# A change to a kernel

A Trainium2 kernel in raw Bass. Each change is traced through the code before it is run; then its result is given, and at the end why.

## The inputs

From the reference program:

~~~python
kernel_name = 'mk_seq_preln_d1_jaxref_r4_45c061'
~~~

The reference program's inputs, by name, type and shape:

~~~text
L0_attn_x: float32 [4, 512, 512]
L0_attn_Wq: float32 [512, 512]
L0_attn_Wk: float32 [512, 512]
L0_attn_Wv: float32 [512, 512]
L0_attn_Wo: float32 [512, 512]
L0_attn_Wg1: float32 [512, 32]
L0_attn_Wg2: float32 [32, 512]
L0_attn_norm_weight: float32 [512]
L0_ffn_gate_W_packed: int32 [4096, 256]
L0_ffn_gate_scales: float32 [4096, 16]
L0_ffn_up_W_packed: int32 [4096, 256]
L0_ffn_up_scales: float32 [4096, 16]
L0_ffn_down_W_packed: int32 [512, 2048]
L0_ffn_down_scales: float32 [512, 128]
~~~

## The kernel

This version passes the check below. Parts that the changes do not touch are left out, as marked.

~~~python
from contextlib import ExitStack
import numpy as np
import concourse.bass as bass
from concourse import mybir
from concourse.alu_op_type import AluOpType as ALU
ACT = mybir.ActivationFunctionType
F32 = mybir.dt.float32
F32R = mybir.dt.float32r
F16 = mybir.dt.float16
I32 = mybir.dt.int32
P = 128
BATCH, SEQ, EMBED = 4, 512, 512
HEADS, HD = 16, 32
MLP = 4096
KT = EMBED // P
CHUNKS = SEQ // P
TILES = BATCH * CHUNKS
QB = 4
BLK = 256
BLOCKS = MLP // BLK
UNITS = 3
PAIRS = 2 * BLOCKS
ROWS = TILES // 2
OPS = 7
A11, S1, A12, A22, S3, S2, S4 = range(OPS)
B11, B21, B22, T1, T2, T3, T4 = range(OPS)
C11, C22, C21, C12 = range(4)
LN_EPS, RMS_EPS = 1e-5, 1e-6
RSQRT_SEED = 1597463007.0
GATE, UP, DOWN = range(UNITS)
# ... lines 31 to 37 stand in the diff
    theta = np.power(f(10000.0), f(-2.0) * np.arange(half, dtype=f) / f(HD)).astype(f)
    ang = np.arange(SEQ, dtype=f)[:, None] * theta[None, :]
    cos, sin = np.cos(ang.astype(np.float64)), np.sin(ang.astype(np.float64))
    rot = np.stack([np.concatenate([cos, cos], 1), np.concatenate([-sin, sin], 1)], 0)
    rot = rot.reshape(2, CHUNKS, P, HD).transpose(2, 0, 1, 3).astype(f)
    lam = -(2.0 ** (-8.0 * (np.arange(HEADS) + 1.0) / HEADS)).astype(f).astype(np.float64)
    i = np.arange(P)
    diff = (i[None, :] - i[:, None]).astype(np.float64)
    mask = np.where(diff[None] >= 0, np.exp(lam[:, None, None] * np.maximum(diff[None], 0)), 0.0)
    mask = mask.reshape(KT, QB, P, P).transpose(2, 1, 0, 3).astype(f)
    decay_q = np.exp(lam[:, None] * (i[None, :] + 1.0)).reshape(KT, QB, P)
    decay_q = np.repeat(decay_q.transpose(1, 0, 2), HD, axis=0).astype(f)
    decay_k = np.exp(lam[None, :] * (P - 1.0 - i[:, None])).astype(f)
    lam_c = np.repeat(np.exp(lam * P).reshape(KT, QB).T, HD, axis=0).astype(f)
# ... lines 52 to 54 left out
def build(nc, x, wq, wk, wv, wo, wg1, wg2, norm_w, packed, scales,
          rot, mask, decay_q, decay_k, lam_c, ident, out):
    ctx = ExitStack()
    with ctx:
# ... lines 59 to 62 left out
        acc = sb("acc", [P, TILES, EMBED])
# ... lines 64 to 70 left out
        ln2 = sb("ln2", [P, TILES, 2])
        r1 = sb("r1", [P, TILES])
        nm1 = sb("nm1", [P, TILES])
        r2 = sb("r2", [P, TILES])
# ... lines 75 to 86 left out
        with ExitStack() as att:
            xn = sb("xn", [P, 512], F32, att)
            xth = sb("xth", [P, KT, P], F32R, att)
# ... lines 90 to 95 left out
            rb = sb("rb", [P, 2, 512], F32, att)
            qa = sb("qa", [P, 2, 512], F32, att)
            xtl = sb("xtl", [P, KT, P], F32R, att)
            kd = sb("kd", [P, 512], F32, att)
            g1s = sb("g1s", [P, KT, 4, HD], F32R, att)
            g2s = sb("g2s", [P, 512], F32R, att)
            g4 = sb("g4", [P, P], F32R, att)
            g4h = sb("g4h", [P, P], F32R, att)
            rotT = sb("rotT", [P, 2, CHUNKS, HD], F32, att)
            qr = sb("qr", [P, 2, 512], F32, att)
            dqT = sb("dqT", [P, KT, P], F32, att)
            qT = sb("qT", [P, KT, P], F32, att)
            kT = sb("kT", [P, KT, P], F32, att)
            maskT = sb("maskT", [P, QB, 512], F32, att)
            vs = sb("vs", [P, 2, 512], F32, att)
            qdT = sb("qdT", [P, KT, P], F32, att)
            st = sb("st", [P, KT, P], F32, att)
            pr = sb("pr", [P, QB, 512], F32, att)
            otl = sb("otl", [P, KT, P], F32R, att)
            nw = sb("nw", [P, KT], F32, att)
            dkT = sb("dkT", [P, HEADS], F32, att)
# ... lines 117 to 124 stand in the diff
        cxa = sb("cxa", [P, 512])
        cxb = sb("cxb", [P, 512])
        xoh1 = sb("xoh1", [P, OPS, 2, 512], F32R)
        xol1 = sb("xol1", [P, OPS, 2, 512], F32R)
        with ExitStack() as att_w:
            w_hi = [sb(f"w_hi{n}", [P, KT, 512], F32R, att_w) for n in range(3)]
            w_lo = [sb(f"w_lo{n}", [P, KT, 512], F32R, att_w) for n in range(3)]
            xst = sb("xst", [P, 2 * OPS * P], F32, att_w)
        xoh0 = sb("xoh0", [P, OPS, 2, 512], F32R)
        xol0 = sb("xol0", [P, OPS, 2, 512], F32R)
        xoh, xol = [xoh0, xoh1], [xol0, xol1]
        w_hi.append(wo_h)
        w_lo.append(wo_l)
        x_stage = [xst[:]] + 4 * [ws[:].rearrange("p a s m -> p (a s m)"), stg[:]]
        def x1_group(k):
            return X1_ORDER[k // 4], 2 * (k % 4), min(2, OPS - 2 * (k % 4)), x_stage[k // 4]
        bank = [ctx.enter_context(nc.psum_tensor(f"bank{n}", [P, 512], F32)) for n in range(8)]
        BQ, BK, BS, BV, BO = bank[0], bank[1], bank[2:6], bank[6], bank[7]
# ... lines 143 to 147 left out
        s_x = [sem(f"s_x{b}") for b in range(BATCH)]
# ... lines 149 to 153 left out
        s_g2 = sem("s_g2")
# ... lines 155 to 160 left out
        s_ghi = sem("s_ghi")
        s_glo = sem("s_glo")
# ... lines 163 to 165 left out
        s_ntl = sem("s_ntl")
# ... lines 167 to 170 left out
        xt_ps, xt_hi, xt_lo = sem("xt_ps"), sem("xt_hi"), sem("xt_lo")
        qk_ps, g1_ps, v_ps, gate_ps = sem("qk_ps"), sem("g1_ps"), sem("v_ps"), sem("gate_ps")
        g_hi, g_lo = sem("g_hi"), sem("g_lo")
        qk_silu = sem("qk_silu")
        v_sb, gate_tanh = sem("v_sb"), sem("gate_tanh")
        rope_a, rope_b, rope_c = sem("rope_a"), sem("rope_b"), sem("rope_c")
        kd_done = sem("kd_done")
# ... lines 178 to 198 left out
        NT = 11
        def batches(eng, body, passage):
            for b in range(BATCH):
                for c in range(CHUNKS - 2 * (b == BATCH - 1)):
                    body(b, c)
            passage()
        def near_end(b, c, ahead):
            return isinstance(b, int) and b * CHUNKS + c + ahead >= TILES
        def at_start(b, c):
            return isinstance(b, int) and b == 0 and c == 0
        def wait(eng, signal, count):
            if not isinstance(count, int) or count > 0:
                eng.wait_ge(signal, count)
        def kvs(b, c):
            return b * (CHUNKS - 1) + c
        block = ctx.enter_context(nc.Block())
        @block.sync
        def _(sp):
            xv = x.rearrange("b (c p) d -> p (b c) d", p=P)
            w_view = [w.rearrange("(k p) n -> p k n", p=P) for w in (wq, wk, wv, wo)]
            def load_x(b):
                sp.dma_start(acc[:, 4 * b:4 * b + 4, :], xv[:, 4 * b:4 * b + 4, :]
                             ).then_inc(s_x[b], 16)
            def load_w(n, slot):
                for h in range(2):
                    sp.dma_start(w_in[:, slot, 1024 * h:1024 * h + 1024]
                                 .rearrange("p (k n) -> p k n", k=2),
                                 w_view[n][:, 2 * h:2 * h + 2, :]).then_inc(s_w[n][h], 16)
            for t in range(2):
# ... lines 228 to 237 stand in the diff
            sp.wait_ge(s_wlo, 2)
            load_w(3, 0)
            sp.dma_start(dqT[:], decay_q).then_inc(s_tab, 16)
            sp.dma_start(dkT[:], decay_k).then_inc(s_tab, 16)
            sp.dma_start(lamT[:], lam_c).then_inc(s_tab, 16)
            sp.dma_start(maskT[:], mask.rearrange("p r g t -> p r (g t)")).then_inc(s_tab, 16)
            for b in range(2, BATCH):
                load_x(b)
            def load_unit(q, u):
                k = q * UNITS + u
                wait(sp, dq_bits, 5 * k)
                sp.dma_start(pk, packed[bass.ds(k, 1), :, :].rearrange("a p w -> p (a w)")
                             ).then_inc(s_pk, 16)
                wait(sp, dq_f, k)
                src = scales[bass.ds(k, 1), :, :].rearrange("a r w -> (a r) w")
                sp.dma_start(sc, src.unsqueeze(1).broadcast_to([8, 16, 512])
# ... lines 254 to 256 left out
            sp.wait_ge(x1t_ps, 4 * ROWS)
            with sp.Fori(1, BLOCKS) as q:
# ... lines 259 to 261 left out
            for t in range(TILES):
                sp.wait_ge(y_add, ROWS * (PAIRS - 2) + t + 1)
                sp.dma_start(ov[:, t, :], acc[:, t, :]).then_inc(s_out, 16)
            sp.wait_ge(s_out, 16 * TILES)
        @block.scalar
        def _(act):
            A = nc.scalar.activation
            act.dma_start(idt[:], ident).then_inc(s_id, 16)
            act.dma_start(g1_in, wg1.rearrange("(k p) n -> p k n", p=P)).then_inc(s_g1, 16)
            def weight_hi(n, slot, h):
                act.wait_ge(s_w[n][h], 16)
                A(w_hi[n][:, 2 * h:2 * h + 2, :],
                  w_in[:, slot, 1024 * h:1024 * h + 1024].rearrange("p (k n) -> p k n", k=2),
                  ACT.Copy).then_inc(s_whi, 1)
            def wo_hi():
                act.wait_ge(s_nw, 16)
                for h in range(2):
                    act.wait_ge(s_w[3][h], 16)
                for k in range(KT):
                    A(w_hi[3][:, k, :], w_in[:, 0, 512 * k:512 * k + 512], ACT.Copy,
                      scale=nw[:, k:k + 1]).then_inc(s_whi, 1)
            def norm1(t, ln):
                act.wait_ge(s_r1, ln)
                act.wait_ge(xt_ps, t)
                A(xn[:], acc[:, bass.ds(t, 1), :].rearrange("p a d -> p (a d)"), ACT.Identity,
                  bias=nm1[:, bass.ds(t, 1)], scale=r1[:, bass.ds(t, 1)]).then_inc(xn_done, 1)
            def xt_hi_(t):
                act.wait_ge(xt_ps, t + 1)
                if t == 1:
# ... lines 291 to 296 stand in the diff
                act.wait_ge(g1_ps, t + 1)
                act.wait_ge(gate_ps, t)
                A(g4h[96:128, :], BS[3][96:128, 0:P], ACT.Copy)
                A(g4[0:96, :], BS[3][0:96, 0:P], ACT.Copy).then_inc(g_hi, 1)
            def silu_qk(t):
                act.wait_ge(qk_ps, t + 1)
                if not (isinstance(t, int) and t == 0):
                    act.wait_ge(rope_c, t)
                A(qa[:, 0, :], BQ[:], ACT.Silu)
                A(qa[:, 1, :], BK[:], ACT.Silu).then_inc(qk_silu, 1)
            def v_copy(t, par):
                act.wait_ge(v_ps, t + 1)
                if not (isinstance(t, int) and t < 2):
                    act.wait_ge(o_ps, t - 1)
                A(vs[:, par, :], BV[:], ACT.Copy).then_inc(v_sb, 1)
            def tanh_gate(t):
                act.wait_ge(gate_ps, t + 1)
                act.wait_ge(xg_done, t)
                A(tg[:], BS[3][:], ACT.Tanh, scale=0.5).then_inc(gate_tanh, 1)
            def ot_copy(t):
                act.wait_ge(o_ps, t + 1)
                act.wait_ge(on_done, t)
                A(xg[:], BO[:], ACT.Copy).then_inc(oT_sb, 1)
            def square(t):
                act.wait_ge(xg_done, t + 1)
                act.wait_ge(ot_ps, t)
                A(sq[:], xg[:], ACT.Square).then_inc(sq_done, 1)
            def ot_hi_(t):
                act.wait_ge(ot_ps, t + 1)
                act.wait_ge(wo_ps, t)
                A(oth[:], BO[:].rearrange("p (k t) -> p k t", k=KT), ACT.Copy).then_inc(ot_hi, 1)
            def wide_hi(k, n, dst, piece):
                act.wait_ge(s_sum, 4 * n + 4)
                A(dst[:, piece, :, :], ws[:, piece, :, :], ACT.Copy).then_inc(dq_hi, 1)
            def down_hi(k, piece):
                act.wait_ge(dq_f, k + 1)
                A(wdh[:, piece, :].rearrange("p (s m) -> p s m", s=4), ws[:, piece, 0:4, :],
                  ACT.Copy).then_inc(dq_hi, 1)
            act.wait_ge(s_id, 16)
            A(tg[:, 0:1], idt[:, 0:1], ACT.Silu)
            weight_hi(0, 0, 0)
            norm1(0, 1)
            weight_hi(0, 0, 1)
            xt_hi_(0)
            weight_hi(1, 1, 0)
            weight_hi(1, 1, 1)
            norm1(1, 1)
            weight_hi(2, 2, 0)
# ... lines 345 to 360 stand in the diff
                act.wait_ge(x1t_ps, g + 1)
                A(xoh[p][:, op:op + n, :, P * j:P * j + P],
                  BX[g][:, 0:2 * n * P].rearrange("p (o a t) -> p o a t", o=n, a=2), ACT.Copy
                  ).then_inc(x1t_hi, 1)
            def qk_copies(t):
                act.wait_ge(qkt_ps, t + 1)
                act.wait_ge(score_ps, QB * t)
                A(qT[:], BS[0][:].rearrange("p (k t) -> p k t", k=KT), ACT.Copy).then_inc(qt_sb, 1)
                A(kT[:], BS[1][:].rearrange("p (k t) -> p k t", k=KT), ACT.Copy).then_inc(kt_sb, 1)
            def tile(b, c):
                t = CHUNKS * b + c
                if not at_start(b, c):
                    tanh_gate(t)
# ... lines 374 to 384 stand in the diff
                    wo_hi()
                ot_copy(t)
                square(t)
                if t == 1:
                    norm1(t + 3, 3)
                if t in UNIT_PARTS:
                    for piece in range(2):
                        if t == UNIT_PARTS[DOWN]:
                            down_hi(DOWN, piece)
                        else:
                            u = UNIT_PARTS.index(t)
                            wide_hi(u, u, wuh if u else wgh, piece)
            def copy(dst, src, signal):
                A(dst, src[:], ACT.Copy).then_inc(signal, 1)
            def gelu_of(n, src):
                A(hx[n][:], src[:], ACT.Gelu_apprx_tanh).then_inc(h_gelu[n], 1)
            def high_of(n, pair):
                act.wait_ge(h_prod[n], pair + 1)
                A(hh[n][:], hx[n][:], ACT.Copy).then_inc(h_hi[n], 1)
            def x1(first, last):
                for g in range(first, last + 1):
                    x1t_hi_(g)
            def passage():
# ... lines 408 to 411 left out
                gate_low(t)
# ... lines 413 to 460 left out
            def pair(q, p):
                P_ = 2 * q + p
                ready = isinstance(q, int) and q == 0
                last = isinstance(q, int) and q == BLOCKS - 1
# ... lines 465 to 517 left out
        def _(dve):
            V = nc.vector
            def newton(steps, v, n, r, base, scale, eps):
                vv, tt = nt_v[:, 0:n], nt_t[:, 0:n]
                k = [0]
                def done(ins):
                    k[0] += 1
                    ins.then_inc(steps, 1)
                    dve.wait_ge(steps, base + k[0])
                done(V.tensor_scalar(vv, v, scale, eps, ALU.mult, ALU.add))
                done(V.tensor_scalar(r.bitcast(I32), vv.bitcast(I32), -0.5, RSQRT_SEED,
                                     ALU.mult, ALU.add))
                for _ in range(3):
                    done(V.scalar_tensor_tensor(out=tt, in0=r, scalar=-0.5, in1=r,
                                                op0=ALU.mult, op1=ALU.mult))
                    done(V.tensor_tensor(tt, tt, vv, ALU.mult))
                    done(V.scalar_tensor_tensor(out=r, in0=tt, scalar=1.5, in1=r,
                                                op0=ALU.add, op1=ALU.mult))
                assert k[0] == NT
            def stats(first, last):
                for t in range(first, last):
                    V.bn_stats(bst1[:, t, :], acc[:, t, :]).then_inc(s_bn1, 1)
            def stats_r(first, last, turn):
                for t in range(first, last):
                    dve.wait_ge(s_bn1, t + 1)
                    V.bn_aggr(ln1[:, t, :], bst1[:, t, :]).then_inc(s_ln1, 1)
                dve.wait_ge(s_ln1, last)
                rows = slice(first, last)
                newton(s_ntl, ln1[:, rows, 1], last - first, r1[:, rows], NT * turn, 1.0, LN_EPS)
                for t in range(first, last, CHUNKS):
                    rows = slice(t, min(t + CHUNKS, last))
                    V.scalar_tensor_tensor(out=nm1[:, rows], in0=ln1[:, rows, 0], scalar=-1.0,
                                           in1=r1[:, rows], op0=ALU.mult, op1=ALU.mult
                                           ).then_inc(s_r1, 1)
            def weight_lo(n, slot, h):
                dve.wait_ge(s_whi, 2 * n + h + 1)
                V.tensor_tensor(w_lo[n][:, 2 * h:2 * h + 2, :],
                                w_in[:, slot, 1024 * h:1024 * h + 1024]
                                .rearrange("p (k n) -> p k n", k=2),
                                w_hi[n][:, 2 * h:2 * h + 2, :].bitcast(F32),
                                ALU.subtract).then_inc(s_wlo, 1)
            def wo_lo():
                dve.wait_ge(s_nw, 16)
                for k in range(KT):
                    dve.wait_ge(s_whi, 6 + k + 1)
                    V.scalar_tensor_tensor(out=w_lo[3][:, k, :],
                                           in0=w_in[:, 0, 512 * k:512 * k + 512],
                                           scalar=nw[:, k:k + 1], in1=w_hi[3][:, k, :].bitcast(F32),
                                           op0=ALU.mult, op1=ALU.subtract).then_inc(s_wlo, 1)
            def xt_lo_(t):
                dve.wait_ge(xt_hi, t + 1)
                if t == 1:
# ... lines 570 to 575 stand in the diff
                dve.wait_ge(g_hi, t + 1)
                V.tensor_tensor(g4[96:128, :], BS[3][96:128, 0:P], g4h[96:128, :].bitcast(F32),
                                ALU.subtract).then_inc(g_lo, 1)
            def gated(t):
                dve.wait_ge(ob_ps, t + 1)
                dve.wait_ge(gate_tanh, t + 1)
                dve.wait_ge(on_done, t)
                V.scalar_tensor_tensor(out=xg[:], in0=tg[:], scalar=1.0, in1=BS[2][:],
                                       op0=ALU.add, op1=ALU.mult).then_inc(xg_done, 1)
            def normed(t):
                dve.wait_ge(sq_done, t + 1)
                V.tensor_reduce(ms[:], sq[:].rearrange("p (h d) -> p h d", d=HD),
                                mybir.AxisListType.X, ALU.add).then_inc(ms_done, 1)
                dve.wait_ge(ms_done, t + 1)
                newton(s_nt, ms[:], HEADS, rr[:], NT * t, 1.0 / HD, 4 * RMS_EPS)
                V.tensor_tensor(sq[:].rearrange("p (h d) -> p h d", d=HD),
                                xg[:].rearrange("p (h d) -> p h d", d=HD),
                                rr[:].unsqueeze(2).broadcast_to([P, HEADS, HD]),
                                ALU.mult).then_inc(on_done, 1)
            def ot_lo_(t):
                dve.wait_ge(ot_hi, t + 1)
                V.tensor_tensor(otl[:], BO[:].rearrange("p (k t) -> p k t", k=KT),
                                oth[:].bitcast(F32), ALU.subtract).then_inc(ot_lo, 1)
            def add_x1(t):
                dve.wait_ge(wo_ps, t + 1)
                row = acc[:, bass.ds(t, 1), :].rearrange("p a d -> p (a d)")
# ... lines 602 to 621 left out
                V.tensor_tensor(nib, nib, pk, ALU.bitwise_or).then_inc(dq_bits, 1)
            def unit_scale(k):
                dve.wait_ge(dq_bits, 5 * k + 5)
                dve.wait_ge(s_sc, 16 * k + 16)
                wait(dve, dq_lo, 2 * k)
                V.scalar_tensor_tensor(out=ws[:, :, 0:4, :].rearrange("p a s m -> p a (s m)"),
                                       in0=nib.bitcast(F16).rearrange("p (w a) -> p a w", a=2),
                                       scalar=16384.0,
                                       in1=sc.unsqueeze(1).broadcast_to([P, 2, 512]),
                                       op0=ALU.mult, op1=ALU.mult).then_inc(dq_f, 1)
            def stats2(n):
                first, last = LN2_ROWS[n], LN2_ROWS[n + 1]
                rows = slice(first, last)
                dve.wait_ge(bst_done, last)
# ... lines 636 to 642 stand in the diff
                                       ).then_inc(s_r2, 1)
            def rope_of(b, c, t, ct):
                flat = "p a (h d) -> p (a h) d"
                dve.wait_ge(qk_silu, t + 1)
                dve.wait_ge(qkt_ps, t)
                if b is not None:
                    dve.wait_ge(kd_done, kvs(b, min(c + 1, CHUNKS - 1)))
                V.tensor_tensor(qr[:].rearrange(flat, d=HD), qa[:].rearrange(flat, d=HD),
                                rotT[:, 0, ct, :].unsqueeze(1).broadcast_to([P, 2 * HEADS, HD]),
                                ALU.mult).then_inc(rope_a, 1)
            V.memset(st[:], 0.0).then_inc(s_st0, 1)
            dve.wait_ge(s_xt0, 32)
            stats(0, 2)
            stats_r(0, 2, 0)
            weight_lo(0, 0, 0)
            xt_lo_(0)
            weight_lo(0, 0, 1)
            weight_lo(1, 1, 0)
            weight_lo(1, 1, 1)
            weight_lo(2, 2, 0)
            dve.wait_ge(s_ghi, 1)
# ... lines 664 to 682 stand in the diff
                dve.wait_ge(o_ps, t)
                V.tensor_tensor(qdT[:], BS[0][:].rearrange("p (k t) -> p k t", k=KT), dqT[:],
                                ALU.mult).then_inc(qd_sb, 1)
            def masked(t):
                for r in range(QB):
                    dve.wait_ge(score_ps, QB * t + r + 1)
                    V.tensor_tensor(pr[:, r, :], BS[r][:], maskT[:, r, :],
                                    ALU.mult).then_inc(prob_sb, 1)
            def state(b, c, src):
                dve.wait_ge(kv_ps, kvs(b, c) + 1)
                if c:
                    dve.wait_ge(st_scaled, b * (CHUNKS - 2) + c)
                else:
                    dve.wait_ge(inter_ps, b * (CHUNKS - 1))
                for r in range(QB):
                    rows, cols = slice(32 * r, 32 * r + 32), slice(32 * r, 32 * r + 32)
                    kv = src[rows, :].rearrange("p (g n) -> p g n", g=KT)[:, :, cols]
                    if c:
                        ins = V.tensor_tensor(st[rows, :, cols], st[rows, :, cols], kv, ALU.add)
                    else:
                        ins = V.tensor_copy(st[rows, :, cols], kv)
                ins.then_inc(st_done, 1)
            def x1t_lo_(g):
                i, op, n, _ = x1_group(g)
                p, j = i // 4, i % 4
                dve.wait_ge(x1t_hi, g + 1)
                if g == 2:
                    dve.wait_ge(x1t_ps, 4)
                if g == 19:
                    dve.wait_ge(wo_ps, TILES)
                part = (slice(None), slice(op, op + n), slice(None), slice(P * j, P * j + P))
                V.tensor_tensor(xol[p][part],
                                BX[g][:, 0:2 * n * P].rearrange("p (o a t) -> p o a t", o=n, a=2),
                                xoh[p][part].bitcast(F32), ALU.subtract).then_inc(x1t_lo, 1)
            def tile(b, c):
                t = CHUNKS * b + c
# ... lines 719 to 731 stand in the diff
                    add_x1(t - 1)
                if at_start(b, c):
                    wo_lo()
                if t == 1:
                    stats_r(4, 8, 2)
# ... lines 737 to 751 stand in the diff
                    stats2(1)
                if t in UNIT_BITS:
                    unit_bits(UNIT_BITS.index(t))
                if t in UNIT_SCALE:
                    unit_scale(UNIT_SCALE.index(t))
                gated(t)
                if c < CHUNKS - 1:
                    state(b, c, BV)
            def add_y(pair, rows, j):
                dve.wait_ge(y_ps, ROWS * pair + j + 1)
                row = acc[:, ROWS * rows + j, :]
                V.tensor_tensor(row, row, BY[j % 2][:], ALU.add).then_inc(y_add, 1)
            def add_y_last(j):
                dve.wait_ge(y_ps, ROWS * (PAIRS - 1) + j + 1)
                row = acc[:, ROWS + j, :]
# ... lines 767 to 772 left out
            def low_of(n, pair):
                dve.wait_ge(h_hi[n], pair + 1)
                V.tensor_tensor(hl[n][:], hx[n][:], hh[n][:].bitcast(F32), ALU.subtract
# ... lines 776 to 788 left out
            def x1(first, last):
                for g in range(first, last + 1):
                    x1t_lo_(g)
            def passage():
# ... lines 793 to 795 left out
                gate_low(t)
                ot_lo_(s - 1)
                rope_of(BATCH - 1, s % CHUNKS, t, t % CHUNKS)
# ... lines 799 to 806 left out
                state(BATCH - 1, s % CHUNKS, BS[0])
# ... lines 808 to 845 left out
            def pair(q, p):
                P_ = 2 * q + p
                ready = isinstance(q, int) and q == 0
                last = isinstance(q, int) and q == BLOCKS - 1
# ... lines 850 to 907 left out
        def _(pool):
            def rope_b_(t, c):
# ... lines 910 to 912 left out
                for s in range(2):
                    ins = nc.gpsimd.tensor_tensor(
                        rb[:].rearrange(half, s=2, d=HD // 2)[:, :, s, :],
                        qa[:].rearrange(half, s=2, d=HD // 2)[:, :, 1 - s, :],
                        rotT[:, 1, c, 16 * s:16 * s + 16].unsqueeze(1)
                        .broadcast_to([P, 2 * HEADS, HD // 2]), ALU.mult)
# ... lines 919 to 921 left out
                nc.gpsimd.tensor_tensor(qr[:], qr[:], rb[:], ALU.add).then_inc(rope_c, 1)
            def decay_k_(b, c, t):
                pool.wait_ge(rope_c, t + 1)
                pool.wait_ge(kv_ps, kvs(b, c))
                nc.gpsimd.tensor_tensor(kd[:].rearrange("p (h d) -> p h d", d=HD),
                                        qr[:, 1, :].rearrange("p (h d) -> p h d", d=HD),
                                        dkT[:].unsqueeze(2).broadcast_to([P, HEADS, HD]),
                                        ALU.mult).then_inc(kd_done, 1)
            def scaled(b, c):
                pool.wait_ge(inter_ps, kvs(b, c))
                pool.wait_ge(st_done, kvs(b, c))
                nc.gpsimd.tensor_tensor(st[:], st[:], lamT[:].unsqueeze(2)
                                        .broadcast_to([P, KT, P]), ALU.mult
# ... lines 935 to 937 left out
            def unit_sums(k, n):
                pool.wait_ge(dq_f, k + 1)
                n4 = 4 * n
                nc.gpsimd.tensor_tensor(part(S3), part(A11), part(S1), ALU.subtract
# ... lines 942 to 945 left out
                nc.gpsimd.tensor_tensor(part(S2), part(S1), part(A11), ALU.subtract
                                        ).then_inc(s_sum, 1)
                pool.wait_ge(s_sum, n4 + 3)
                nc.gpsimd.tensor_tensor(part(S4), part(A12), part(S2), ALU.subtract
                                        ).then_inc(s_sum, 1)
            def wide_lo(k, hi, lo):
                for piece in range(2):
                    pool.wait_ge(dq_hi, 2 * k + piece + 1)
                    nc.gpsimd.tensor_tensor(lo[:, piece, :, :], ws[:, piece, :, :],
                                            hi[:, piece, :, :].bitcast(F32), ALU.subtract
                                            ).then_inc(dq_lo, 1)
            def down_lo(k):
                for piece in range(2):
                    pool.wait_ge(dq_hi, 2 * k + piece + 1)
                    nc.gpsimd.tensor_tensor(wdl[:, piece, :].rearrange("p (s m) -> p s m", s=4),
                                            ws[:, piece, 0:4, :],
                                            wdh[:, piece, :].bitcast(F32)
# ... lines 963 to 969 stand in the diff
            def x1_sums(n):
                i, src = X1_ORDER[n], x_stage[n]
                p, j = i // 4, i % 4
                ta, tb = ROWS * p + j, ROWS * p + 4 + j
                def x(op):
                    return src[:, 256 * op:256 * op + 256]
                def half(t, h):
                    return acc[:, t, 256 * h:256 * h + 256].rearrange("p (m n) -> p n m", n=2)
                if n:
                    pool.wait_ge(dq_lo, 2 * UNITS)
                if n >= 3:
                    pool.wait_ge(x1t_ps, 4 * n - 4)
                pool.wait_ge(s_r2, (1, 1, 1, 1, 2, 3, 3, 4)[i])
                for t, h, op in ((ta, 0, B11), (ta, 1, B21), (tb, 0, T4), (tb, 1, B22)):
                    nc.gpsimd.tensor_scalar(x(op).rearrange("p (n m) -> p n m", n=2), half(t, h),
                                            r2[:, t:t + 1], nm2[:, t:t + 1], ALU.mult, ALU.add
# ... lines 986 to 988 left out
                nc.gpsimd.tensor_tensor(x(T1), x(T4), x(B11), ALU.subtract).then_inc(xs_done, 1)
                nc.gpsimd.tensor_tensor(x(T3), x(B22), x(T4), ALU.subtract).then_inc(xs_done, 1)
                pool.wait_ge(xs_done, done + 1)
                nc.gpsimd.tensor_tensor(x(T2), x(B22), x(T1), ALU.subtract).then_inc(xs_done, 1)
                pool.wait_ge(xs_done, done + 3)
                nc.gpsimd.tensor_tensor(x(T4), x(B21), x(T2), ALU.subtract).then_inc(xs_done, 1)
            def tile(b, c):
                t = CHUNKS * b + c
                rope_b_(t + 1, (c + 1) % CHUNKS)
                if c == CHUNKS - 1:
                    decay_k_(b + 1, 0, t + 1)
                if 1 <= c < CHUNKS - 1:
                    scaled(b, c)
                if c + 1 < CHUNKS - 1:
                    decay_k_(b, c + 1, t + 1)
                if t in UNIT_SCALE[:2]:
                    unit_sums(UNIT_SCALE.index(t), UNIT_SCALE.index(t))
                if t == UNIT_PARTS[GATE]:
                    wide_lo(GATE, wgh, wgl)
                if t == UNIT_PARTS[UP]:
                    wide_lo(UP, wuh, wul)
                if t == UNIT_PARTS[DOWN]:
# ... lines 1011 to 1013 left out
            def passage():
                rope_b_(TILES - 1, CHUNKS - 1)
                scaled(BATCH - 1, CHUNKS - 2)
# ... lines 1017 to 1019 left out
            def pair(q, p):
                ready = isinstance(q, int) and q == 0
                last = isinstance(q, int) and q == BLOCKS - 1
# ... lines 1023 to 1032 left out
        def _(pe):
            def split3(dst, ws, xs, start, stop):
                (w_h, w_l), (x_h, x_l) = ws, xs
                pe.matmul(dst, w_h, x_h, start=start, stop=False)
                pe.matmul(dst, w_h, x_l, start=False, stop=False)
                return pe.matmul(dst, w_l, x_h, start=False, stop=stop)
            def project(dst, n, halves=None, x=(xth, xtl)):
                for k in range(KT):
                    if halves and k in (0, 2):
                        pe.wait_ge(halves[0], halves[1] + k // 2)
                    ins = split3(dst[:], (x[0][:, k, :], x[1][:, k, :]),
                                 (w_hi[n][:, k, :], w_lo[n][:, k, :]), k == 0, k == KT - 1)
                return ins
            def transposes(dst, src):
                for k in range(KT):
                    ins = pe.transpose(dst[:, P * k:P * k + P], src[:, P * k:P * k + P], idt[:])
                return ins
# ... lines 1050 to 1055 stand in the diff
                transposes(BV, xn).then_inc(xt_ps, 1)
            def qk_transpose(t):
                pe.wait_ge(rope_c, t + 1)
                transposes(BS[0], qr[:, 0, :])
                transposes(BS[1], qr[:, 1, :]).then_inc(qkt_ps, 1)
            def q_ready(t):
                pe.wait_ge(xt_hi, t + 1)
                pe.wait_ge(xt_lo, t + 1)
                pe.wait_ge(qk_silu, t)
            def q_part(k, x=(xth, xtl)):
                split3(BQ[:], (x[0][:, k, :], x[1][:, k, :]), (w_hi[0][:, k, :], w_lo[0][:, k, :]),
                       k == 0, k == KT - 1)
            def x_of(t):
                return (oth, otl) if t == 1 else (xth, xtl)
            def k_project(t):
                pe.wait_ge(qk_silu, t)
                if not (isinstance(t, int) and t < 3):
                    pe.wait_ge(x1_done, t - 2)
                first = isinstance(t, int) and t == 0
                project(BK, 1, (s_wlo, 3) if first else None, x_of(t)).then_inc(qk_ps, 1)
# ... lines 1076 to 1084 left out
            def v_project(t):
                first = isinstance(t, int) and t == 0
                project(BV, 2, (s_wlo, 5) if first else None, x_of(t)).then_inc(v_ps, 1)
            def gate2(t):
                pe.wait_ge(g_lo, t + 1)
                pe.wait_ge(prob_sb, QB * t)
                pe.matmul(BS[3][:], g4[:], g2s[:], start=True, stop=True).then_inc(gate_ps, 1)
            def o_transpose(t):
                pe.wait_ge(on_done, t + 1)
                transposes(BO, sq).then_inc(ot_ps, 1)
            def o_ready(t):
                pe.wait_ge(ot_lo, t + 1)
                if not (isinstance(t, int) and t == 0):
# ... lines 1098 to 1109 left out
            def inter():
                for g in range(KT):
                    ins = pe.matmul(BO[:, P * g:P * g + P], st[:, g, :], qdT[:, g, :],
                                    start=(g == 0), stop=False, skip_group_check=True)
                ins.then_inc(inter_ps, 1)
            def intra(t, c):
                pe.wait_ge(prob_sb, QB * t + QB)
                for g in range(KT):
                    for r in range(QB):
                        h = QB * g + r
                        ins = pe.matmul(BO[HD * r:HD * r + HD, P * g:P * g + P],
                                        vs[:, c % 2, HD * h:HD * h + HD],
                                        pr[:, r, P * g:P * g + P],
# ... lines 1123 to 1136 left out
            def x1(first, last):
                for g in range(first, last + 1):
# ... lines 1139 to 1149 left out
                    w_h, w_l = w[0][:, a, slot, :], w[1][:, a, slot, :]
                    x_h, x_l = xoh[p][:, op, a, :], xol[p][:, op, a, :]
                    pe.matmul(dst[:], w_h, x_h, start=start and a == 0, stop=False,
                              skip_group_check=True)
                    pe.matmul(dst[:], w_h, x_l, start=False, stop=False, skip_group_check=True)
                    ins = pe.matmul(dst[:], w_l, x_h, start=False, stop=a == 1,
                                    skip_group_check=True)
                ins.then_inc(signal, 1)
            def gate(dst, slot, p, op, start):
                product(dst, (wgh, wgl), slot, p, op, start, g_ps)
            def up(dst, slot, p, op, start):
                product(dst, (wuh, wul), slot, p, op, start, u_ps)
            def cleared(n):
                for _ in range(n):
# ... lines 1164 to 1170 stand in the diff
            for _ in range(2):
                pe.matmul(cleared_bank[:], st[:, 0, :], st[:].rearrange("p k t -> p (k t)"),
                          start=True, stop=True)
            pe.wait_ge(s_wlo, 1)
            q_ready(0)
            for k in range(KT):
                if k == 2:
                    pe.wait_ge(s_wlo, 2)
                q_part(k)
            k_project(0)
            x_transpose(1)
# ... lines 1182 to 1200 stand in the diff
                v_project(t + 1)
                if not at_start(b, c):
                    o_transpose(t - 1)
                pe.wait_ge(qt_sb, t + 1)
                pe.wait_ge(kt_sb, t + 1)
                pe.wait_ge(qd_sb, t + 1)
                if not at_start(b, c):
                    pe.wait_ge(xg_done, t)
# ... lines 1209 to 1215 stand in the diff
                        q_part(k)
                else:
                    pe.wait_ge(qk_silu, t + 2)
                    if t == 1:
                        pe.wait_ge(s_wlo, 10)
                    o_ready(t - 1)
                    for k in range(KT):
                        o_part(k, BK)
                if c:
                    pe.wait_ge(st_done, kvs(b, c))
# ... lines 1226 to 1232 stand in the diff
                    gate2(1)
                    o_back(0)
                    return
                if c < CHUNKS - 1:
                    o_back(t)
                q_ready(t + 2)
                for k in range(KT):
                    if c == CHUNKS - 1 and k == 2:
                        o_back(t)
                    q_part(k)
                gate2(t + 1)
            def passage():
                s, t, b = TILES - 2, TILES - 1, BATCH - 1
                c = t % CHUNKS
                qk_transpose(s)
# ... lines 1248 to 1263 left out
                pe.wait_ge(v_sb, t + 1)
# ... lines 1265 to 1267 left out
                gate2(t)
# ... lines 1269 to 1280 left out
                qk_transpose(t)
# ... lines 1282 to 1358 left out
            def pair(q, p):
                P_ = 2 * q + p
                ready = isinstance(q, int) and q == 0
                def rows(*js):
# ... lines 1363 to 1399 left out
                rows(0)
                pe.wait_ge(g_copy, 3 * P_ + 3)
                gate(GA, A22, p, T4, False)
                rows(1)
                pe.wait_ge(g_sum, 3 * P_ + 2)
                gate(GC, S4, p, B22, False)
                rows(2, 3)
# ... lines 1407 to 1410 left out
                rows(4)
                wait(pe, h_prod[C11], P_)
                up(UB, A12, p, B21, True)
                rows(5)
                pe.wait_ge(u_copy, 3 * P_ + 1)
                up(UA, S2, p, T2, False)
                rows(6)
                wait(pe, h_prod[C12], P_)
                up(UC, S1, p, T1, True)
                rows(7)
# ... lines 1421 to 1449 left out
def lay_out(inputs):
# ... lines 1451 to 1456 left out
    return {
        "x": inputs["L0_attn_x"], "wq": inputs["L0_attn_Wq"], "wk": inputs["L0_attn_Wk"],
        "wv": inputs["L0_attn_Wv"], "wo": inputs["L0_attn_Wo"], "wg1": inputs["L0_attn_Wg1"],
        "wg2": inputs["L0_attn_Wg2"], "norm_w": inputs["L0_attn_norm_weight"].reshape(KT, P).T,
# ... lines 1461 to 1476 left out
~~~

## The check

Each version is built for the chip and then run in the instruction-level simulator with its race detector on. The run must end, and the outputs must be finite and agree with the reference within bounds. A version can fail by a data race, a semaphore race, a deadlock, NaN or inf, wrong values, a read of memory that it has not written, or a refusal by the build. The simulator fills memory that was never written with NaN and refuses most reads of bytes that still belong to an earlier tile.

## Change 1, to the kernel above

~~~diff
--- before.py
+++ after.py
@@ -31,7 +31,7 @@
 LN2_ROWS = (0, 8, 13, 15, 16)
 X1_ORDER = (2, 0, 1, 3, 4, 5, 6, 7)
 X1_BANKS = (0, 6, 1, 0, 6, 1, 0, 6, 1, 0, 6, 1, 0, 6, 1, 0, 5, 2, 5, 2, 5, 7, 5, 7, 5, 7, 5, 7, 5, 7, 5, 6)
-UNIT_BITS, UNIT_SCALE, UNIT_PARTS = (3, 6, 9), (5, 7, 10), (6, 8, 11)
+UNIT_BITS, UNIT_SCALE, UNIT_PARTS = (5, 7, 9), (6, 8, 10), (7, 9, 11)
 def shape_constants():
     f = np.float32
     half = HD // 2
@@ -117,8 +117,8 @@
             lamT = sb("lamT", [P, KT], F32, att)
             ms = sb("ms", [P, HEADS], F32, att)
             rr = sb("rr", [P, HEADS], F32, att)
-            g1_in = rb[:, 1, 0:KT * HD].rearrange("p (k d) -> p k d", k=KT)
-            g2_in = rb[:, 0, :]
+            g1_in = pr[:, 1, 0:KT * HD].rearrange("p (k d) -> p k d", k=KT)
+            g2_in = pr[:, 0, :]
         hx = [sb(f"hx{n}", [P, 512]) for n in range(4)]
         hh = [sb(f"hh{n}", [P, 512], F32R) for n in range(4)]
         hl = [sb(f"hl{n}", [P, 512], F32R) for n in range(4)]
@@ -228,10 +228,10 @@
                 sp.dma_start(acc[:, t, :], xv[:, t, :]).then_inc(s_xt0, 16)
             load_w(0, 0)
             load_w(1, 1)
+            sp.dma_start(g2_in, wg2.unsqueeze(0).broadcast_to([4, HD, 512])).then_inc(s_g2, 16)
+            sp.dma_start(acc[:, 2:CHUNKS, :], xv[:, 2:CHUNKS, :]).then_inc(s_x[0], 16)
             load_w(2, 2)
-            sp.dma_start(g2_in, wg2.unsqueeze(0).broadcast_to([4, HD, 512])).then_inc(s_g2, 16)
             sp.dma_start(rotT[:], rot).then_inc(s_rot, 16)
-            sp.dma_start(acc[:, 2:CHUNKS, :], xv[:, 2:CHUNKS, :]).then_inc(s_x[0], 16)
             load_x(1)
             sp.dma_start(nw[:], norm_w).then_inc(s_nw, 16)
             sp.wait_ge(s_whi, 2)
@@ -291,6 +291,11 @@
                     A(oth[:], BO[:].rearrange("p (k t) -> p k t", k=KT), ACT.Copy
                       ).then_inc(xt_hi, 1)
                     return
+                if t == 2:
+                    act.wait_ge(v_ps, 1)
+                    A(xth[:], BO[:].rearrange("p (k t) -> p k t", k=KT), ACT.Copy
+                      ).then_inc(xt_hi, 1)
+                    return
                 act.wait_ge(v_ps, t)
                 A(xth[:], BV[:].rearrange("p (k t) -> p k t", k=KT), ACT.Copy).then_inc(xt_hi, 1)
             def gate_low(t):
@@ -345,16 +350,15 @@
             act.wait_ge(s_g1, 16)
             A(g1s[:], g1_in.unsqueeze(2).broadcast_to([P, KT, 4, HD]), ACT.Copy).then_inc(s_ghi, 1)
             weight_hi(2, 2, 1)
+            act.wait_ge(s_g2, 16)
+            A(g2s[:], g2_in, ACT.Copy).then_inc(s_ghi, 1)
             xt_hi_(1)
             silu_qk(0)
             gate_low(0)
-            act.wait_ge(s_g2, 16)
-            A(g2s[:], g2_in, ACT.Copy).then_inc(s_ghi, 1)
+            norm1(2, 2)
             v_copy(0, 0)
             tanh_gate(0)
-            norm1(2, 2)
             silu_qk(1)
-            gate_low(1)
             def x1t_hi_(g):
                 i, op, n, _ = x1_group(g)
                 p, j = i // 4, i % 4
@@ -374,11 +378,13 @@
                 qk_copies(t)
                 if not at_start(b, c):
                     silu_qk(t + 1)
-                    gate_low(t + 1)
+                gate_low(t + 1)
+                if at_start(b, c):
+                    xt_hi_(2)
                 v_copy(t + 1, (c + 1) % 2)
                 if not at_start(b, c):
                     ot_hi_(t - 1)
-                xt_hi_(t + 2)
+                    xt_hi_(t + 2)
                 if not near_end(b, c, 3) and t != 1:
                     norm1(t + 3, 2 if t == 0 else 3 if t < 5 else 4 if t < 9 else 5)
                 if t == 0:
@@ -570,6 +576,10 @@
                     V.tensor_tensor(otl[:], BO[:].rearrange("p (k t) -> p k t", k=KT),
                                     oth[:].bitcast(F32), ALU.subtract).then_inc(xt_lo, 1)
                     return
+                if t == 2:
+                    V.tensor_tensor(xtl[:], BO[:].rearrange("p (k t) -> p k t", k=KT),
+                                    xth[:].bitcast(F32), ALU.subtract).then_inc(xt_lo, 1)
+                    return
                 V.tensor_tensor(xtl[:], BV[:].rearrange("p (k t) -> p k t", k=KT),
                                 xth[:].bitcast(F32), ALU.subtract).then_inc(xt_lo, 1)
             def gate_low(t):
@@ -636,7 +646,7 @@
                 for t in range(first, last):
                     V.bn_aggr(ln2[:, t, :], bst1[:, t, :]).then_inc(ln2_done, 1)
                 dve.wait_ge(ln2_done, last)
-                newton(s_ntl, ln2[:, rows, 1], last - first, r2[:, rows], NT * (5 + n), 1.0,
+                newton(s_ntl, ln2[:, rows, 1], last - first, r2[:, rows], NT * (4 + n), 1.0,
                        LN_EPS)
                 V.scalar_tensor_tensor(out=nm2[:, rows], in0=ln2[:, rows, 0], scalar=-1.0,
                                        in1=r2[:, rows], op0=ALU.mult, op1=ALU.mult
@@ -664,19 +674,18 @@
             V.tensor_tensor(g1s[:, :, 2, :], g1_in, g1s[:, :, 2, :].bitcast(F32),
                             ALU.subtract).then_inc(s_glo, 1)
             weight_lo(2, 2, 1)
+            dve.wait_ge(s_ghi, 2)
+            V.tensor_tensor(g2s[32:64, :], g2_in[32:64, :], g2s[32:64, :].bitcast(F32),
+                            ALU.subtract).then_inc(s_glo, 1)
             dve.wait_ge(s_x[0], 16)
             stats(2, 4)
             stats_r(2, 4, 1)
             xt_lo_(1)
             gate_low(0)
-            dve.wait_ge(s_ghi, 2)
-            V.tensor_tensor(g2s[32:64, :], g2_in[32:64, :], g2s[32:64, :].bitcast(F32),
-                            ALU.subtract).then_inc(s_glo, 1)
             dve.wait_ge(s_rot, 16)
             rope_of(None, 0, 0, 0)
             dve.wait_ge(s_x[1], 16)
             stats(4, 8)
-            gate_low(1)
             dve.wait_ge(s_tab, 16 * 4)
             def decayed_q(t):
                 dve.wait_ge(qt_sb, t + 1)
@@ -719,13 +728,12 @@
                 if not at_start(b, c):
                     normed(t - 1)
                 decayed_q(t)
-                if not at_start(b, c):
-                    gate_low(t + 1)
+                gate_low(t + 1)
+                if at_start(b, c):
+                    xt_lo_(2)
                 rope_of(b, c, t + 1, (c + 1) % CHUNKS)
                 if not at_start(b, c):
                     ot_lo_(t - 1)
-                else:
-                    xt_lo_(2)
                 masked(t)
                 if not at_start(b, c):
                     xt_lo_(t + 2)
@@ -737,15 +745,11 @@
                 if t == 2:
                     dve.wait_ge(s_x[2], 16)
                     stats(8, 12)
+                if t == 3:
+                    dve.wait_ge(s_x[3], 16)
+                    stats(12, 16)
                 if t == 4:
-                    stats_r(8, 12, 3)
-                if t == 5:
-                    dve.wait_ge(s_x[3], 16)
-                    stats(12, 14)
-                if t == 7:
-                    stats(14, 16)
-                if t == 8:
-                    stats_r(12, 16, 4)
+                    stats_r(8, 16, 3)
                 if t == 11:
                     stats2(0)
                 if t == 13:
@@ -963,7 +967,6 @@
                                             .rearrange("p (s m) -> p s m", s=4), ALU.subtract
                                             ).then_inc(dq_lo, 1)
             pool.wait_ge(s_rot, 16)
-            pool.wait_ge(s_glo, 2)
             rope_b_(0, 0)
             pool.wait_ge(s_tab, 16 * 4)
             decay_k_(0, 0, 0)
@@ -1050,6 +1053,10 @@
             def x_transpose(t):
                 pe.wait_ge(xn_done, t + 1)
                 if isinstance(t, int) and t == 1:
+                    transposes(BO, xn).then_inc(xt_ps, 1)
+                    return
+                if isinstance(t, int) and t == 2:
+                    pe.wait_ge(xt_lo, 2)
                     transposes(BO, xn).then_inc(xt_ps, 1)
                     return
                 pe.wait_ge(v_sb, t)
@@ -1164,7 +1171,7 @@
                     pe.matmul(BV[:], st[:, 0, :], st[:].rearrange("p k t -> p (k t)"),
                               start=True, stop=True)
             pe.wait_ge(s_st0, 1)
-            cleared(4)
+            cleared(6)
             pe.wait_ge(s_id, 16)
             x_transpose(0)
             cleared_bank = BO
@@ -1182,19 +1189,21 @@
             pe.wait_ge(s_glo, 1)
             gate1(0)
             v_project(0)
-            pe.wait_ge(s_glo, 2)
-            gate2(0)
             q_ready(1)
             for k in range(KT):
                 q_part(k, x_of(1))
+            pe.wait_ge(s_glo, 2)
+            gate2(0)
             def tile(b, c):
                 t = CHUNKS * b + c
                 if not at_start(b, c):
                     qk_transpose(t)
                 k_project(t + 1)
+                if at_start(b, c):
+                    x_transpose(2)
+                    qk_transpose(t)
                 gate1(t + 1)
                 if at_start(b, c):
-                    qk_transpose(t)
                     pe.wait_ge(v_sb, 1)
                 else:
                     pe.wait_ge(st_done, kvs(b, c))
@@ -1209,7 +1218,8 @@
                 pe.wait_ge(g_lo, t + 2)
                 for g in range(KT):
                     scores(g)
-                x_transpose(t + 2)
+                if not at_start(b, c):
+                    x_transpose(t + 2)
                 if at_start(b, c):
                     q_ready(2)
                     for k in range(KT):
@@ -1226,7 +1236,7 @@
                     inter()
                 intra(t, c)
                 if c < CHUNKS - 1:
-                    pe.wait_ge(v_sb, t + 1)
+                    pe.wait_ge(v_sb, t + 2)
                     pe.wait_ge(xt_lo, t + 3)
                     kv_product(b, c, BV)
                 if at_start(b, c):
~~~

### Trace

1. The hunks in order.
- Unit schedule: BITS (5,7,9), SCALE (6,8,10), PARTS (7,9,11).
- `g1_in`, `g2_in` move from `rb` to `pr[:, 1, 0:128]`, `pr[:, 0, :]`.
- sync: the `s_g2` and `s_x[0]` loads move ahead of `load_w(2, 2)`.
- scalar `xt_hi_`: a t == 2 case reads BO and waits `v_ps` 1.
- scalar prologue: the g2s copy and `norm1(2, 2)` move earlier; `gate_low(1)` leaves.
- scalar tile: `gate_low(t + 1)` for every t; `xt_hi_(2)` earlier in tile 0.
- vector `xt_lo_`: a t == 2 case reads BO.
- vector `stats2`: base NT*(4+n).
- vector prologue: g2s low part earlier; `gate_low(1)` leaves.
- vector tile: `gate_low(1)` and `xt_lo_(2)` before `rope_of`.
- vector statistics: stats(12,16) at t=3, stats_r(8,16,3) at t=4.
- gpsimd: the `s_glo` 2 wait goes.
- tensor: x_transpose(2) into BO after `xt_lo` 2; cleared(6); gate2(0) after q of tile 1; x_transpose(2) and qk_transpose(0) before gate1(1); kv_product waits `v_sb` t+2.

2. Staging in `pr`. `pr` is [P, 4, 512] F32 and is allocated before the alias is formed, so both slices fit. Its writers are the two DMAs and `masked`. Can `masked(0)` overwrite staging still being read? Scalar reads g1_in and then raises `s_ghi` to 1; it reads g2_in after `s_g2` 16 and raises it to 2. Vector waits for `s_ghi` 1 and 2 before its own low parts, so both scalar reads are ordered before any later vector write. Vector's own reads raise `s_glo` to 1 and 2, tensor waits for `s_glo` 1 before gate1(0) and 2 before gate2(0), and `masked(0)` waits on `score_ps`, which tensor raises after both waits. The DMAs completed before the reads. Closed.

3. The removed gpsimd wait. It protected `rb`, the old staging, from `rope_b_(0)`. No DMA lands in `rb` now, so nothing remains for it to order. gate2(0) keeps its own `s_glo` 2, and vector raises 1 for g1s and then 2 for g2s.

4. BO for tile 2. BO last held the transpose of tile 1, read by `xt_hi_(1)` and `xt_lo_(1)`. x_transpose(2) waits `xt_lo` 2, and that vector instruction itself waited `xt_hi` 2, so both readers are finished. `xn` holds tile 2 by `xn_done` 3. The readers of BO are then `xt_hi_(2)` after `xt_ps` 3, and `xt_lo_(2)` after `xt_hi` 3, so scalar and vector do not share the bank at once. The next BO writer is `intra(0, 0)`. Before it, tile 0 runs `q_ready(2)`, which waits `xt_hi` 3 and `xt_lo` 3. Closed.

5. xth and xtl for tile 2. Is `v_ps` 1 enough, where the common path would ask 2? Tile 1's operands are oth/otl through `x_of(1)`, so xth's last reader for tile 0 is v_project(0), behind q, k and gate1 of tile 0 in tensor order. `v_ps` 1 covers it. xtl is written after `xt_hi` 3, which follows that wait. Next, xt_hi_(3) waits `v_ps` 3, after tile 2's q, k and v. oth is rewritten by ot_hi_(0) after `ot_ps` 1, issued after v_project(2), so tile 1's reads are over.

6. BV. x_transpose(2) used to sit in BV and to wait `v_sb` 2, which kept kv_product(0,0) away from `v_copy(1)`. With that gone, would `v_sb` t+1 = 1 leave a collision on BV? The changed line waits `v_sb` t+2 = 2, and `v_copy(1)` runs in scalar tile 0. For t=1 it is `v_sb` 3, already demanded by x_transpose(3). For the last, t=13, it is 15, from v_copy(14) in tile 13.

7. Order around tile 0, tested for a cycle.
- Tensor: gate1(0), v_project(0), q of 1 (`xt_hi` 2, `xt_lo` 2, `qk_silu` 1), gate2(0), k_project(1), x_transpose(2), qk_transpose(0) (`rope_c` 1), gate1(1), wait `v_sb` 1, v_project(1), then `qt_sb`, `kt_sb`, `qd_sb` 1, `g_lo` 2, scores.
- Scalar: g2s, xt_hi_(1), silu_qk(0), gate_low(0), norm1(2), v_copy(0), tanh_gate(0), silu_qk(1), qk_copies(0), gate_low(1), xt_hi_(2), v_copy(1).
- Vector: g2s low, stats_r(2,4,1), xt_lo_(1), gate_low(0), rope_of for tile 0, decayed_q(0), gate_low(1), xt_lo_(2), rope_of for tile 1, masked(0).

norm1(2) needs `s_r1` 2, from stats_r(2,4,1), whose scalar needs all lie earlier. tanh_gate(0) needs gate2(0), which needs nothing later on scalar. silu_qk(1) needs k_project(1). qk_copies(0) needs qk_transpose(0), which now stands ahead of gate1(1), so gate_low(1) behind it can be met. rope_of for tile 1 needs `qk_silu` 2, `qkt_ps` 1 and `kd_done` 1 from decay_k_(0,0,0) in the gpsimd prologue. No cycle appears.

8. BS[3] and g4. gate_low(1) waits `g1_ps` 2 and `gate_ps` 1, so gate2(0) has read g4 before it is rewritten. Its low part waits `g_hi` 2. Scores overwrite BS[3] only after `g_lo` 2. gate1's own waits are left out; in the printed order scalar's tanh_gate(0) still precedes gate_low(1), and gate1's place against gate2(0) is unchanged. qk_transpose(0) writes BS[0] and BS[1], unread before qk_copies(0); decayed_q reads BS[0] after `qt_sb`.

9. LayerNorm statistics. Newton turns 0, 1, 2, 3 advance `s_ntl` to 44; stats2(0) starts at 11*4 = 44, stats2(1) at 55. `s_r1`: 1, 2, 3, then range(8, 16, 4) gives 4 and 5. norm1(8) at t=5 asks 4; norm1(12) at t=9 asks 5; both come after the t=4 work. `s_bn1` reaches 16 in order through 2, 4, 8, 12. Width n=8 matches stats2(0). acc rows 12 to 15 are loaded (`s_x[3]`), far ahead of add_x1 for those rows.

10. Unit schedule. k=0: bits at 5, scale at 6 (dq_f 1), sums in gpsimd tile 6 (s_sum 4), wide_hi at 7, wide_lo in gpsimd tile 7 (dq_lo 2). k=1: bits at 7, after scale 0 read `nib`; scale at 8 waits dq_lo 2; parts at 9, dq_lo 4. k=2: bits at 9, scale at 10 waits dq_lo 4, parts at 11. Does scale 2 one tile after the UP parts lock up? wide_hi in scalar tile 9 follows square(9), needing gated(9) from vector tile 9, not tile 10. gpsimd reaches wide_lo after tile 9's rope and decay. The loads ask dq_bits 5 and dq_f 1 for unit 1, met at tiles 5 and 6. It holds.

11. cleared(6) writes only BV, before x_transpose(0) in tensor order.

12. Nothing printed fails. The riskiest access is kv_product(0,0) writing BV while `v_copy(1)` might still read it, closed by `pe.wait_ge(v_sb, t + 2)`; next is the BO reuse, closed by `pe.wait_ge(xt_lo, 2)` and `q_ready(2)`. The remaining doubt is gate1's unseen waits. The version is expected to pass.

Verdict before the run: it passes the check (chance of passing: 88 in 100).

### Result

The version passed the check.

## Why change 1 passed

A near version failed with a data race:

~~~text
PsumBankConflict: PSUM bank conflict (core 0): PE WRITE(bank6) and the earlier Activation READ(bank6) both use PSUM bank 6, partitions 0-31, and nothing orders them: the earlier instruction is Activation instruction #30 and engine PE is only synchronized with Activation instructions through #29.
Prior Instruction I-238 : ACT Activation wait:S[v_ps]>=2 out=[dt.float32@vs_set+512:[[1024, 128], [1, 512]]] in=[dt.float32@bank6_set:[[512, 128], [1, 512]], 0, 1, 0] func=ActivationFunctionType.Copy  update:S[v_sb]++1
[cut]
~~~

From that version to this one:

~~~diff
--- before.py
+++ after.py
@@ -1237,5 +1237,5 @@
                 intra(t, c)
                 if c < CHUNKS - 1:
-                    pe.wait_ge(v_sb, t + 1)
+                    pe.wait_ge(v_sb, t + 2)
                     pe.wait_ge(xt_lo, t + 3)
                     kv_product(b, c, BV)
~~~

The change could most easily have broken at the first write of `kv_product(0, 0, BV)`. BV is `bank[6]`, and `v_copy(1)` reads it on the scalar engine.

In the earlier kernel `x_transpose(2)` took the common path: it waited `v_sb` for 2 and wrote BV, so everything later on the tensor queue followed `v_copy(1)`. The change sends that transpose to BO behind `pe.wait_ge(xt_lo, 2)`, and that protection goes. `v_copy(0)` raises `v_sb` to 1 and `v_copy(1)` to 2, so the old `t + 1` would ask only for 1 at t = 0. `pe.wait_ge(v_sb, t + 2)` asks for 2.

The near version differs in that one line. Its message names I-238, waiting `v_ps` >= 2 and reading bank 6 into `vs` at +512, which is `v_copy(1)`. PE is synchronized only through Activation #29, likely `xt_hi_(2)`, which stands just before it and whose count `q_ready(2)` awaits. The PE write is likely `kv_product(0, 0)`; its instruction is cut off.

The rule is in the message and in the Trainium skill's PSUM page: two engines must not touch one bank and quadrant unordered. On trn2 two such accesses raise `PSUM_COLLISION` when they fall at the same time. From t = 1 on, `x_transpose(t + 2)` already waits for `t + 2`.

The trace in hindsight. The forecast was right. Step 6 decided it: it found that the moved transpose had held `kv_product(0,0)` behind `v_copy(1)`, and it closed the gap with the `t + 2` wait. Step 12 named the same access as the riskiest, and the near version's message confirms that pair's scalar side.

Its counts of `v_sb` (2, 3 and 15), `s_ntl` (44 and 55), `s_r1` (4 and 5) and `dq_lo` (2 and 4) recount the same. Step 8 rested partly on left-out lines, the waits inside `gate1`; the pass settles that doubt for the simulator only. The doubts about a cycle in step 7 and about the unit schedule in step 10 are settled likewise.

To carry over. When a change moves a PSUM write to another bank, list the waits that went with the old write and check that each later writer of the old bank still waits for that bank's last reader on another engine, above all in the first trip.
